# Graph message-passing layer with residual and two layer norms as one five-engine raw kernel: ring-buffered gathers, pairwise duplicate merging, scatter-add, then a pipelined normalisation pass

A Trainium2 kernel in raw Bass, reviewed for correctness before it was run.

## The reference

~~~python
import numpy as np
import jax
import jax.numpy as jnp
def _softmax(x, axis=-1):
    return jax.nn.softmax(x, axis=axis)
def _gelu(x):
    return jax.nn.gelu(x, approximate=True)
def _silu(x):
    return jax.nn.silu(x)
def _sigmoid(x):
    return jax.nn.sigmoid(x)
def _layernorm(x, axis=-1, eps=1e-05):
    m = jnp.mean(x, axis=axis, keepdims=True)
    v = jnp.var(x, axis=axis, keepdims=True)
    return (x - m) / jnp.sqrt(v + eps)
def _scatter_add(tgt, idx, src, axis=0):
    return tgt.at[idx].add(src)
def _segment_sum(src, seg, n):
    return jax.ops.segment_sum(src, seg, n)
kernel_name = 'mk_gnn_resnorm_d1_gnn_r64_caf647'
def setup_inputs(seed: int=0):
    np.random.seed(seed)
    _w = jnp.asarray
    def _rec_inputs():
        import jax
        import jax.numpy as jnp
        _gk = jax.random.key(seed)
        x = -0.0007083 + 1.001 * jax.random.normal(jax.random.fold_in(_gk, 1), (100000, 48), jnp.float32)
        src = jax.random.randint(jax.random.fold_in(_gk, 2), (25000,), 0, 100000, jnp.int32)
        dst = jax.random.randint(jax.random.fold_in(_gk, 3), (25000,), 0, 100000, jnp.int32)
        _o = jnp.argsort(dst, stable=True)
        src = src[_o]
        dst = dst[_o]
        edge_attr_40 = jax.random.uniform(jax.random.fold_in(_gk, 12), (25000, 40), jnp.float32, 0.0, 1)
        edge_weight = jax.random.uniform(jax.random.fold_in(_gk, 14), (25000,), jnp.float32, 0.0, 6.99999)
        node_type_119 = jax.random.randint(jax.random.fold_in(_gk, 15), (100000,), 0, 119, jnp.int32)
        node_vec = jax.random.uniform(jax.random.fold_in(_gk, 16), (100000,), jnp.float32, 0.0, 1.49999)
        return (x, src, dst, edge_attr_40, edge_weight, node_type_119, node_vec)
    x, src, dst, edge_attr_40, edge_weight, node_type_119, node_vec = _rec_inputs()
    def _L0_gnn_setup():
        import jax, jax.numpy as jnp
        import numpy as np
        CUTOFF = 6.0
        LN_EPS = 1e-05
        key = jax.random.key(seed)
        ks = jax.random.split(key, 16)
        N, E, H, R, NEL, G = (50000, 12500, 48, 40, 119, 32)
        inp = {'h': jax.random.normal(ks[0], (N, H), jnp.float32), 'edge_index': jax.random.randint(ks[1], (2, E), 0, N, jnp.int64), 'edge_attr': jax.random.uniform(ks[2], (E, R), jnp.float32), 'distances': jax.random.uniform(ks[3], (E,), jnp.float32) * 7.0, 'atom_z': jax.random.randint(ks[4], (N,), 0, NEL, jnp.int64), 'node_mult': jax.random.uniform(ks[5], (N,), jnp.float32) + 0.5, 'batch': jnp.zeros((N,), jnp.int64), 'W1': jax.random.normal(ks[6], (H, R), jnp.float32) / np.sqrt(R), 'b1': jax.random.normal(ks[7], (H,), jnp.float32) * 0.01, 'W2': jax.random.normal(ks[8], (H, H), jnp.float32) / np.sqrt(H), 'b2': jax.random.normal(ks[9], (H,), jnp.float32) * 0.01, 'emb': jax.random.normal(ks[10], (NEL, G), jnp.float32) * 0.01, 'adaptW': jax.random.normal(ks[11], (G, G), jnp.float32) * 0.01, 'gamma': jnp.ones((H,), jnp.float32), 'beta': jnp.zeros((H,), jnp.float32)}
        return inp
    _L0_gnn_all = _L0_gnn_setup()
    _L0_gnn_in = {k: v for k, v in _L0_gnn_all.items() if k in ('W1', 'b1', 'W2', 'b2', 'emb', 'adaptW', 'gamma', 'beta')}
    del _L0_gnn_all
    return {'x': x, 'src': src, 'dst': dst, 'edge_attr_40': edge_attr_40, 'edge_weight': edge_weight, 'node_type_119': node_type_119, 'node_vec': node_vec, 'L0_gnn_W1': _L0_gnn_in['W1'], 'L0_gnn_b1': _L0_gnn_in['b1'], 'L0_gnn_W2': _L0_gnn_in['W2'], 'L0_gnn_b2': _L0_gnn_in['b2'], 'L0_gnn_emb': _L0_gnn_in['emb'], 'L0_gnn_adaptW': _L0_gnn_in['adaptW'], 'L0_gnn_gamma': _L0_gnn_in['gamma'], 'L0_gnn_beta': _L0_gnn_in['beta']}
def reference(x, src, dst, edge_attr_40, edge_weight, node_type_119, node_vec, L0_gnn_W1, L0_gnn_b1, L0_gnn_W2, L0_gnn_b2, L0_gnn_emb, L0_gnn_adaptW, L0_gnn_gamma, L0_gnn_beta):
    import jax
    import jax.numpy as jnp
    def _L0_gnn_ref(h, edge_index, edge_attr, distances, atom_z, node_mult, batch, W1, b1, W2, b2, emb, adaptW, gamma, beta):
        import jax, jax.numpy as jnp
        import numpy as np
        CUTOFF = 6.0
        LN_EPS = 1e-05
        src, dst = (edge_index[0], edge_index[1])
        N = h.shape[0]
        gate = jax.nn.silu(edge_attr @ W1.T + b1) @ W2.T + b2
        ei = emb[atom_z[src]]
        ej = emb[atom_z[dst]]
        adapt_logit = jnp.sum(ei * (ej @ adaptW.T), axis=-1, keepdims=True)
        gate = gate + adapt_logit
        cw = jnp.where(distances < CUTOFF, 0.5 * (jnp.cos(jnp.pi * distances / CUTOFF) + 1.0), 0.0)
        mj = node_mult[dst]
        msg = gate * h[dst] * (cw * mj)[:, None]
        agg = jax.ops.segment_sum(msg, src, num_segments=N)
        tot = jax.ops.segment_sum(mj, src, num_segments=N)
        agg = agg / jnp.clip(tot, 1e-08, None)[:, None]
        x = h + agg
        mu = jnp.mean(x, axis=-1, keepdims=True)
        var = jnp.mean(jnp.square(x - mu), axis=-1, keepdims=True)
        return (x - mu) / jnp.sqrt(var + LN_EPS) * gamma + beta
    edge_index = jnp.stack([src, dst])
    batch0 = jnp.zeros((100000,), jnp.int32)
    x = _layernorm(x + _L0_gnn_ref(x, edge_index, edge_attr_40, edge_weight, node_type_119, node_vec, batch0, L0_gnn_W1, L0_gnn_b1, L0_gnn_W2, L0_gnn_b2, L0_gnn_emb, L0_gnn_adaptW, L0_gnn_gamma, L0_gnn_beta), axis=-1)
    return x
_drawn_inputs = setup_inputs
def setup_inputs(seed=0):
    import zlib
    import numpy as np
    out = dict(_drawn_inputs(seed))
    spreads = {'L0_gnn_gamma': (1.0, 0.2), 'L0_gnn_beta': (0.0, 0.1)}
    factors = {'node_vec': 64.0,
     'L0_gnn_b1': 64.0,
     'L0_gnn_b2': 45.691,
     'L0_gnn_emb': 64.0,
     'L0_gnn_adaptW': 64.0}
    for name, (base, spread) in spreads.items():
        noise = np.random.default_rng([zlib.crc32(name.encode()), seed]).standard_normal(out[name].shape)
        drawn = base * np.exp(spread * noise) if base else spread * noise
        out[name] = jnp.asarray(drawn.astype(out[name].dtype))
    for name, factor in factors.items():
        out[name] = (out[name] * factor).astype(out[name].dtype)
    return out
~~~

## The kernel

A first version; none has passed the check yet.

The kernel keeps centred node features resident in SBUF and streams 25,000 edges in 49 chunks of four 128-edge tiles. Each chunk gathers destination rows and source types, forms the gate and messages, merges duplicate sources over each pair of tiles with mask matmuls, and scatter-adds the first occurrences into a DRAM table. A second phase streams that table in 46 steps of 17 rows per partition. It divides by the weight totals, applies both layer norms and stores the result, reusing the first phase's arena; all synchronisation is by hand-counted semaphores.

~~~python
from contextlib import ExitStack
import concourse.bass as bass
from concourse import mybir
ALU = mybir.AluOpType
ACT = mybir.ActivationFunctionType
BF16 = mybir.dt.bfloat16
F32 = mybir.dt.float32
I32 = mybir.dt.int32
AX_X = mybir.AxisListType.X
P = 128
N = 100000
H = 48
E = 25000
R_ATTR = 40
NZ = 119
G = 32
CUTOFF = 6.0
EPS = 1e-5
TOT_MIN = 1e-8
C = 4
EC = C * P
NCH = -(-E // EC)
EPAD = NCH * EC
NT = NCH * C
RING = 4
PEEL = RING + 1
assert (NCH - PEEL) % RING == 0
W = H + 2
S = H + 1
TRASH = N
PAD_ROW = N + 2 * P
SUM_J = 784
SUM_ROWS = P * SUM_J
CLEAR_J = 28
CLEAR_REP = 4
assert SUM_ROWS > PAD_ROW and SUM_J % (CLEAR_J * CLEAR_REP) == 0
NJ = N // P
REST = N - NJ * P
XJ = NJ + 1
CJ = 17
NST = XJ // CJ
assert NST * CJ == XJ
X_PARTS = 4
def gnn_resnorm(nc, x, table, src_row, cols, src_col, weight, attr, node_z, w1, b1, w2, b2, emb_t, adapt_t,
                gamma, beta, out):
    sums = nc.dram_tensor("sums", (SUM_ROWS, S), F32, kind="Internal").ap()
    ctx = ExitStack()
    with ctx:
        def sb(name, shape, dt):
            return ctx.enter_context(nc.sbuf_tensor(name, shape, dt))
        def sem(name):
            return ctx.enter_context(nc.semaphore(name))
        def bank(name):
            return ctx.enter_context(nc.psum_tensor(name, [P, 512], F32))
        xc = sb("xc", [P, XJ, H], F32)
        arena = sb("arena", [P, 8 * CJ * H + 2 * CJ], F32)
        at = [0]
        def carve(n):
            at[0] += n
            assert at[0] <= 8 * CJ * H + 2 * CJ
            return arena[:, at[0] - n:at[0]]
        row = [carve(EC).bitcast(I32) for _ in range(2)]
        att = [carve(EC) for _ in range(2)]
        hid = [carve(EC) for _ in range(2)]
        clear = carve(CLEAR_J * S)
        mask = [carve(2 * 3 * P) for _ in range(2)]
        at[0] = 0
        agg_t = [carve(CJ * S).rearrange("p (j c) -> p j c", c=S) for _ in range(2)]
        y_t = [carve(CJ * H).rearrange("p (j c) -> p j c", c=H) for _ in range(2)]
        z_t = [carve(CJ * H).rearrange("p (j c) -> p j c", c=H) for _ in range(2)]
        sq1 = carve(CJ * H).rearrange("p (j c) -> p j c", c=H)
        sq2 = carve(CJ * H).rearrange("p (j c) -> p j c", c=H)
        col = [sb(f"col{r}", [P, 2 * C], I32) for r in range(RING)]
        zg = [sb(f"zg{r}", [P, C], I32) for r in range(RING)]
        tg = [sb(f"tg{r}", [P, C, W], F32) for r in range(RING)]
        idx = [sb(f"idx{r}", [P, C], I32) for r in range(RING)]
        zb = [sb(f"zb{q}", [P, C], BF16) for q in range(2)]
        onehot = [sb(f"onehot{q}", [P, EC], BF16) for q in range(2)]
        gated = [sb(f"gated{q}", [P, C, H], F32) for q in range(2)]
        msg = sb("msg", [P, C, H], F32)
        rhs = [sb(f"rhs{q}", [P, C, S], F32) for q in range(2)]
        agg = [sb(f"agg{q}", [P, C, S], F32) for q in range(2)]
        cnt = sb("cnt", [P, C], F32)
        moved = sb("moved", [P, C], F32)
        wj = sb("wj", [P, C], F32)
        wb = sb("wb", [P, C], F32)
        wj_a = [sb(f"wj_a{q}", [P, C], F32) for q in range(2)]
        wb_a = [sb(f"wb_a{q}", [P, C], F32) for q in range(2)]
        adapt = sb("adapt", [P, C], F32)
        picked = sb("picked", [P, C, NZ], BF16)
        msum = sb("msum", [P, C, 1], F32)
        xsum = sb("xsum", [P, 2 * CJ, 1], F32)
        srci = sb("srci", [P, NT], I32)
        srcf = sb("srcf", [P, NT], F32)
        trash = sb("trash", [P, NT], F32)
        cw = sb("cw", [P, NT], F32)
        wt = sb("wt", [P, NT], F32)
        ph = sb("ph", [P, NT], F32)
        ti = sb("ti", [P, NT], I32)
        tf = sb("tf", [P, NT], F32)
        tri = sb("tri", [P, 2 * P], F32)
        ident = sb("ident", [P, P], BF16)
        lane = sb("lane", [P, 1], F32)
        types = sb("types", [P, NZ], F32)
        w1s = sb("w1s", [R_ATTR, H], F32)
        b1s = sb("b1s", [H, 1], F32)
        w2s = sb("w2s", [H + 1, H], F32)
        embs = sb("embs", [G, NZ], F32)
        adps = sb("adps", [G, G], F32)
        vts = sb("vts", [G, NZ], F32)
        pair = [sb(f"pair{n}", [NZ, NZ], BF16) for n in range(3)]
        prest = sb("prest", [NZ, NZ], F32)
        gam = sb("gam", [P, 1, H], F32)
        bet = sb("bet", [P, 1, H], F32)
        bsum = sb("bsum", [P, 1, 1], F32)
        eps = sb("eps", [P, 1], F32)
        rt = sb("rt", [P, CJ, 1], F32)
        ss = [sb(f"ss{n}", [P, CJ, 1], F32) for n in range(2)]
        sd = [sb(f"sd{n}", [P, CJ, 1], F32) for n in range(2)]
        rs = [sb(f"rs{n}", [P, CJ, 1], F32) for n in range(2)]
        vsum = sb("vsum", [P, CJ, 1], F32)
        p_type, p_hid, p_gate, p_pair, p_agg = (bank(n) for n in ("p_type", "p_hid", "p_gate", "p_pair", "p_agg"))
        s_w = sem("s_w")
        s_x = sem("s_x")
        s_clear = sem("s_clear")
        s_zero = sem("s_zero")
        s_col = [sem(f"s_col{r}") for r in range(RING)]
        s_row = [sem(f"s_row{q}") for q in range(2)]
        s_tg = [sem(f"s_tg{r}") for r in range(RING)]
        s_zg = [sem(f"s_zg{r}") for r in range(RING)]
        s_sc = sem("s_sc")
        s_pool = sem("s_pool")
        s_pe = sem("s_pe")
        s_cst = sem("s_cst")
        s_xpad = sem("s_xpad")
        s_set = sem("s_set")
        s_vt = sem("s_vt")
        s_pair0 = sem("s_pair0")
        s_sin = sem("s_sin")
        s_zb = sem("s_zb")
        s_bc = sem("s_bc")
        s_oh = sem("s_oh")
        s_aa = sem("s_aa")
        s_ad = sem("s_ad")
        s_g1 = sem("s_g1")
        s_si = sem("s_si")
        s_g2 = sem("s_g2")
        s_wj = sem("s_wj")
        s_wb = sem("s_wb")
        s_gp = sem("s_gp")
        s_mask = sem("s_mask")
        s_moved = sem("s_moved")
        s_idx = sem("s_idx")
        s_m1 = sem("s_m1")
        s_m2 = sem("s_m2")
        s_msg = sem("s_msg")
        s_ag = sem("s_ag")
        s_ev = sem("s_ev")
        s_xs = sem("s_xs")
        s_xd = sem("s_xd")
        s_agg = [sem(f"s_agg{q}") for q in range(2)]
        s_out = [sem(f"s_out{q}") for q in range(2)]
        s_rm = sem("s_rm")
        s_rt = sem("s_rt")
        s_t = sem("s_t")
        s_z1 = sem("s_z1")
        s_y = sem("s_y")
        s_q1 = sem("s_q1")
        s_s1 = sem("s_s1")
        s_d1 = sem("s_d1")
        s_r1 = sem("s_r1")
        s_u = sem("s_u")
        s_v = sem("s_v")
        s_vs = sem("s_vs")
        s_vc = sem("s_vc")
        s_z2 = sem("s_z2")
        s_q2 = sem("s_q2")
        s_s2 = sem("s_s2")
        s_d2 = sem("s_d2")
        s_r2 = sem("s_r2")
        s_o = sem("s_o")
        SETUP_DMAS = 12
        block = ctx.enter_context(nc.Block())
        def chunks(eng, body):
            for c in range(PEEL):
                body(c, c)
            with eng.Fori(0, (NCH - PEEL) // RING) as i:
                for k in range(RING):
                    body(i * RING + (PEEL + k), PEEL + k)
        def uses(c, first, ring):
            return (c - first % ring) // ring + 1 if isinstance(c, int) else None
        def nth(c, first, ring, each):
            if isinstance(c, int):
                return (c // ring + 1) * each
            return (c - first % ring) * (each // ring) + each
        @block.sync
        def _(sp):
            def load(c, f):
                r, q = f % RING, f % 2
                if f >= RING:
                    sp.wait_ge(s_msg, c - (RING - 1))
                sp.dma_start(col[r][:, :], cols[bass.ds(c, 1)].rearrange("a p k -> (a p) k")).then_inc(s_col[r], 16)
                if f >= 2:
                    sp.wait_ge(s_mask, c - 1)
                    sp.wait_ge(s_g1, c - 1)
                sp.dma_start(row[q][:, :], src_row[bass.ds(c, 1), :].partition_broadcast(P).rearrange("p a k -> p (a k)")).then_inc(s_row[q], 16)
                sp.dma_start(att[q][0:R_ATTR, :], attr[bass.ds(c, 1)].rearrange("a r k -> (a r) k")).then_inc(s_row[q], 16)
            chunks(sp, load)
            def rows(t, k):
                return t[0:NJ * P, :].rearrange("(p j) c -> p (j c)", p=P)[:, bass.ds(k, 1)]
            for q in range(2):
                pass
            sp.wait_ge(s_sc, NCH * 2 * 32)
            def fetch(k, f):
                q = f % 2
                if f >= 2:
                    sp.wait_ge(s_t, k - 1)
                sp.dma_start(agg_t[q], sums[0:NJ * P, :].rearrange("(p j) c -> p j c", p=P)[:, bass.ds(k * CJ, CJ), :]
                             ).then_inc(s_agg[q], 16)
            def store(k, f):
                q = f % 2
                sp.wait_ge(s_o, k + 1)
                sp.dma_start(out[0:NJ * P, :].rearrange("(p j) c -> p j c", p=P)[:, bass.ds(k * CJ, CJ), :], z_t[q]
                             ).then_inc(s_out[q], 16)
            fetch(0, 0)
            fetch(1, 1)
            fetch(2, 2)
            store(0, 0)
            with sp.Fori(0, (NST - 4) // 2) as i:
                for k in range(2):
                    fetch(i * 2 + (3 + k), 3 + k)
                    store(i * 2 + (1 + k), 1 + k)
            last = NST - 1
            q = last % 2
            sp.wait_ge(s_t, last - 1)
            sp.dma_start(agg_t[q][:, 0:CJ - 1, :], sums[0:NJ * P, :].rearrange("(p j) c -> p j c", p=P)[:, last * CJ:NJ, :]).then_inc(s_agg[q], 16)
            sp.dma_start(agg_t[q][0:REST, CJ - 1, :], sums[NJ * P:N, :]).then_inc(s_agg[q], 16)
            for k in range(NST - 3, NST - 1):
                store(k, k)
            sp.wait_ge(s_o, NST)
            sp.dma_start(out[0:NJ * P, :].rearrange("(p j) c -> p j c", p=P)[:, last * CJ:NJ, :], z_t[q][:, 0:CJ - 1, :]).then_inc(s_out[q], 16)
            sp.dma_start(out[NJ * P:N, :], z_t[q][0:REST, CJ - 1, :]).then_inc(s_out[q], 16)
            sp.wait_ge(s_out[0], 16 * ((NST + 1) // 2) + (16 if q == 0 else 0))
            sp.wait_ge(s_out[1], 16 * (NST // 2) + (16 if q == 1 else 0))
        @block.gpsimd
        def _(pool):
            nc.gpsimd.memset(clear, 0.0).then_inc(s_clear, 1)
            nc.gpsimd.memset(tri[:, :], 1.0).then_inc(s_cst, 1)
            nc.gpsimd.memset(ident[:, :], 0.0).then_inc(s_cst, 1)
            nc.gpsimd.iota(lane[:, :], [[0, 1]], base=0, channel_multiplier=1,
                           allow_small_or_imprecise_dtypes=True).then_inc(s_cst, 1)
            nc.gpsimd.iota(types[:, :], [[1, NZ]], base=0, channel_multiplier=0,
                           allow_small_or_imprecise_dtypes=True).then_inc(s_cst, 1)
            nc.gpsimd.iota(trash[:, :].rearrange("p (g b) -> p g b", b=2), [[0, NT // 2], [P, 2]], base=TRASH,
                           channel_multiplier=1, allow_small_or_imprecise_dtypes=True).then_inc(s_cst, 1)
            pool.wait_ge(s_cst, 5)
            nc.gpsimd.affine_select(out=tri[:, P:2 * P], in_=tri[:, P:2 * P], compare_op=ALU.is_ge, fill=0.0,
                                    base=0, pattern=[[-1, P]], channel_multiplier=1).then_inc(s_cst, 1)
            nc.gpsimd.affine_select(out=ident[:, :], in_=ident[:, :], compare_op=ALU.not_equal, fill=1.0,
                                    base=0, pattern=[[-1, P]], channel_multiplier=1).then_inc(s_cst, 1)
            def gather(c, f, ts):
                r = f % RING
                if 0 in ts:
                    pool.wait_ge(s_col[r], nth(c, f, RING, 16))
                    if f >= RING:
                        pool.wait_ge(s_msg, c - (RING - 1))
                pool.sem_inc(s_pool, 1)
                for t in ts:
                    pool.indirect_dma_start(tg[r][:, t, :], None, table, bass.IndirectOffsetOnAxis(
                        ap=col[r][:, C + t:C + t + 1], axis=0)).then_inc(s_tg[r], 16)
                    pool.indirect_dma_start(zg[r][:, t:t + 1], None, node_z, bass.IndirectOffsetOnAxis(
                        ap=col[r][:, t:t + 1], axis=0)).then_inc(s_zg[r], 16)
            def scatter(c, f, g):
                r, q = f % RING, f % 2
                if g == 0:
                    pool.wait_ge(s_ev, c + 1)
                    pool.wait_ge(s_idx, c + 1)
                if not (f == 0 and g == 0):
                    pool.wait_ge(s_sc, c * 64 + 32 * g)
                else:
                    pool.wait_ge(s_zero, 16 * (SUM_J // (CLEAR_J * CLEAR_REP)))
                pool.sem_inc(s_pool, 1)
                for t in (2 * g, 2 * g + 1):
                    pool.indirect_dma_start(sums, bass.IndirectOffsetOnAxis(ap=idx[r][:, t:t + 1], axis=0),
                                            agg[q][:, t, :], None, compute_op=ALU.add).then_inc(s_sc, 16)
            LAG = 3
            def turn(c, f):
                gather(c, f, (0, 1))
                if f >= LAG:
                    scatter(c - LAG, f - LAG, 0)
                gather(c, f, (2, 3))
                if f >= LAG:
                    scatter(c - LAG, f - LAG, 1)
            chunks(pool, turn)
            for c in range(NCH - LAG, NCH):
                scatter(c, c, 0)
                scatter(c, c, 1)
            def mean(k, f):
                q = f % 2
                pool.wait_ge(s_rt, k + 1)
                if f >= 2:
                    pool.wait_ge(s_vc, k - 1)
                nc.gpsimd.tensor_tensor(y_t[q], agg_t[q][:, :, 0:H], rt[:, :, :].broadcast_to([P, CJ, H]), ALU.mult).then_inc(s_t, 1)
                if f >= 2:
                    pool.wait_ge(s_out[q], nth2(k, f) - 16)
                nc.gpsimd.tensor_tensor(z_t[q], xc[:, bass.ds(k * CJ, CJ), :], bet[:, :, :].broadcast_to([P, CJ, H]), ALU.add).then_inc(s_z1, 1)
            def nth2(k, f):
                if isinstance(k, int):
                    return (k // 2 + 1) * 16
                return (k - f % 2) * 8 + 16
            def first_norm(k, f):
                q = f % 2
                pool.wait_ge(s_r1, k + 1)
                nc.gpsimd.tensor_tensor(y_t[q], y_t[q], rs[0][:, :, :].broadcast_to([P, CJ, H]), ALU.mult).then_inc(s_u, 1)
            def last_norm(k, f):
                q = f % 2
                pool.wait_ge(s_r2, k + 1)
                nc.gpsimd.tensor_tensor(z_t[q], z_t[q], rs[1][:, :, :].broadcast_to([P, CJ, H]), ALU.mult).then_inc(s_o, 1)
            def step(k, f):
                mean(k, f)
                if f >= 1:
                    last_norm(k - 1, f - 1)
                first_norm(k, f)
            pool.wait_ge(s_xd, NCH - PEEL + 1)
            for k in range(4):
                step(k, k)
            with pool.Fori(0, (NST - 4) // 2) as i:
                for k in range(2):
                    step(i * 2 + (4 + k), 4 + k)
            last_norm(NST - 1, NST - 1)
        @block.scalar
        def _(act):
            act.dma_start(srci[:, :], src_col).then_inc(s_w, 16)
            act.dma_start(wt[:, :], weight).then_inc(s_w, 16)
            act.dma_start(embs[:, :], emb_t).then_inc(s_w, 16)
            act.dma_start(adps[:, :], adapt_t).then_inc(s_w, 16)
            act.dma_start(w1s[:, :], w1).then_inc(s_w, 16)
            act.dma_start(b1s[:, :], b1).then_inc(s_w, 16)
            act.dma_start(w2s[0:H, :], w2).then_inc(s_w, 16)
            act.dma_start(w2s[H:H + 1, :], b2).then_inc(s_w, 16)
            act.dma_start(gam[:, 0, :], gamma.partition_broadcast(P).rearrange("p a k -> p (a k)")).then_inc(s_w, 16)
            act.dma_start(bet[:, 0, :], beta.partition_broadcast(P).rearrange("p a k -> p (a k)")).then_inc(s_w, 16)
            act.wait_ge(s_clear, 1)
            big = CLEAR_J * CLEAR_REP
            zeros = clear.rearrange("p (a k) -> p a k", a=1).broadcast_to([P, CLEAR_REP, CLEAR_J * S])
            for n in range(SUM_J // big):
                act.dma_start(sums.rearrange("(p j) c -> p (j c)", p=P)[:, n * big * S:(n + 1) * big * S].rearrange(
                    "p (a k) -> p a k", a=CLEAR_REP), zeros).then_inc(s_zero, 16)
            act.wait_ge(s_xpad, 1)
            step = -(-NJ // X_PARTS)
            for n in range(X_PARTS):
                a, b = n * step, min(NJ, (n + 1) * step)
                act.dma_start(xc[:, a:b, :], x[0:NJ * P, :].rearrange("(p j) c -> p j c", p=P)[:, a:b, :]).then_inc(s_x, 16)
            act.dma_start(xc[0:REST, NJ, :], x[NJ * P:N, :]).then_inc(s_x, 16)
            act.wait_ge(s_set, 10)
            nc.scalar.activation(tf[:, :], ph[:, :], ACT.Sin, scale=6.283185).then_inc(s_sin, 1)
            act.wait_ge(s_w, 16 * 10)
            def chunk(c, f, tail=False):
                q = f % 2
                if not tail:
                    act.wait_ge(s_g1, c + 1)
                    if f >= 2:
                        act.wait_ge(s_g2, c - 1)
                    nc.scalar.activation(hid[q][0:H, :], p_hid[0:H, 0:EC], ACT.Silu, bias=b1s[:, :]).then_inc(s_si, 1)
                if f >= 1:
                    act.wait_ge(s_ag, c)
                    if f >= 3:
                        act.wait_ge(s_sc, (c - 2) * 64)
                    nc.scalar.activation(agg[1 - q][:, :, :].rearrange("p t k -> p (t k)"), p_agg[:, 0:C * S], ACT.Copy).then_inc(s_ev, 1)
                if not tail:
                    act.wait_ge(s_g2, c + 1)
                    act.wait_ge(s_wb, c + 1)
                    if f >= 2:
                        act.wait_ge(s_m1, c - 1)
                    for t in range(C):
                        last = nc.scalar.activation(gated[q][:, t, :], p_gate[:, t * H:(t + 1) * H], ACT.Identity,
                                                    scale=wj_a[q][:, t:t + 1], bias=wb_a[q][:, t:t + 1])
                    last.then_inc(s_gp, 1)
            chunks(act, chunk)
            chunk(NCH, NCH, tail=True)
            def step_a(k, f):
                q = f % 2
                act.wait_ge(s_y, k + 1)
                if f >= 1:
                    act.wait_ge(s_s1, k)
                nc.scalar.activation(sq1, y_t[q], ACT.Square).then_inc(s_q1, 1)
            def step_b(k, f):
                q = f % 2
                act.wait_ge(s_z2, k + 1)
                if f >= 1:
                    act.wait_ge(s_s2, k)
                nc.scalar.activation(sq2, z_t[q], ACT.Square).then_inc(s_q2, 1)
            def root_a(k, f):
                act.wait_ge(s_s1, k + 1)
                if f >= 1:
                    act.wait_ge(s_r1, k)
                nc.scalar.activation(sd[0][:, :, :], ss[0][:, :, :], ACT.Sqrt, scale=1.0 / H, bias=eps[:, :]).then_inc(s_d1, 1)
            def root_b(k, f):
                act.wait_ge(s_s2, k + 1)
                if f >= 1:
                    act.wait_ge(s_r2, k)
                nc.scalar.activation(sd[1][:, :, :], ss[1][:, :, :], ACT.Sqrt, scale=1.0 / H, bias=eps[:, :]).then_inc(s_d2, 1)
            def step(k, f):
                if f >= 1:
                    step_b(k - 1, f - 1)
                step_a(k, f)
                if f >= 1:
                    root_b(k - 1, f - 1)
                root_a(k, f)
            for k in range(4):
                step(k, k)
            with act.Fori(0, (NST - 4) // 2) as i:
                for k in range(2):
                    step(i * 2 + (4 + k), 4 + k)
            step_b(NST - 1, NST - 1)
            root_b(NST - 1, NST - 1)
        @block.vector
        def _(dve):
            done = [0]
            def link(ins):
                done[0] += 1
                ins.then_inc(s_set, 1)
                dve.wait_ge(s_set, done[0])
            V = nc.vector
            V.memset(xc[:, NJ, :], 0.0).then_inc(s_xpad, 1)
            V.memset(eps[:, :], EPS)
            for q in range(2):
                link(V.memset(hid[q][0:H + 1, :], 1.0))
            dve.wait_ge(s_w, 16 * 10)
            link(V.tensor_scalar(ph[:, :], wt[:, :], 1.0 / (2 * CUTOFF), None, ALU.mult))
            link(V.tensor_copy(ti[:, :], ph[:, :]))
            link(V.tensor_copy(tf[:, :], ti[:, :]))
            link(V.scalar_tensor_tensor(ph[:, :], ph[:, :], 0.25, tf[:, :], ALU.add, ALU.subtract))
            link(V.tensor_scalar(tf[:, :], ph[:, :], 0.5, None, ALU.is_gt))
            link(V.tensor_tensor(ph[:, :], ph[:, :], tf[:, :], ALU.subtract))
            link(V.tensor_scalar(tf[:, :], ph[:, :], -0.5, None, ALU.is_lt))
            link(V.tensor_tensor(ph[:, :], ph[:, :], tf[:, :], ALU.add))
            assert done[0] == 10
            link(V.tensor_copy(srcf[:, :], srci[:, :]))
            dve.wait_ge(s_cst, 7)
            link(V.tensor_tensor(trash[:, :], trash[:, :], srcf[:, :], ALU.subtract))
            link(V.reduce_sum(bsum[:, :, :], bet[:, :, :], axis=AX_X))
            link(V.scalar_tensor_tensor(bet[:, :, :], bsum[:, :, :].broadcast_to([P, 1, H]), -1.0 / H, bet[:, :, :], ALU.mult, ALU.add))
            dve.wait_ge(s_sin, 1)
            link(V.tensor_scalar(tf[:, :], tf[:, :], 0.5, 0.5, ALU.mult, ALU.add))
            link(V.scalar_tensor_tensor(cw[:, :], wt[:, :], CUTOFF, tf[:, :], ALU.is_lt, ALU.mult))
            dve.wait_ge(s_vt, 1)
            link(V.tensor_copy(vts[:, :], p_hid[0:G, 0:NZ]))
            s_vts = done[0]
            dve.wait_ge(s_pair0, 1)
            link(V.tensor_copy(prest[:, :], p_pair[0:NZ, 0:NZ]))
            for n in range(3):
                link(V.tensor_copy(pair[n][:, :], prest[:, :]))
                if n < 2:
                    link(V.tensor_tensor(prest[:, :], prest[:, :], pair[n][:, :], ALU.subtract))
            assert done[0] == SET_TOTAL and s_vts == SET_VTS
            def chunk(c, f, tail=False):
                r, q = f % RING, f % 2
                if not tail:
                    dve.wait_ge(s_zg[r], nth(c, f, RING, 64))
                    V.tensor_copy(zb[q][:, :], zg[r][:, :]).then_inc(s_zb, 1)
                    dve.wait_ge(s_row[q], nth(c, f, 2, 32))
                    if f >= 2:
                        dve.wait_ge(s_ag, c - 1)
                    if f >= 1:
                        dve.wait_ge(s_moved, c)
                    for g in range(2):
                        for b in range(2):
                            t = 2 * g + b
                            last = V.scalar_tensor_tensor(
                                mask[q][:, g * 3 * P + b * P:g * 3 * P + b * P + (b + 1) * P],
                                row[q][:, 2 * g * P:(2 * g + b + 1) * P], srcf[:, bass.ds(c * C + t, 1)],
                                tri[:, (1 - b) * P:2 * P], ALU.is_equal, ALU.mult, accum_out=cnt[:, t:t + 1])
                    last.then_inc(s_mask, 1)
                    if f >= PEEL:
                        lo = (c - PEEL) * CJ
                        if f == PEEL:
                            dve.wait_ge(s_x, 16 * (X_PARTS + 1))
                        V.reduce_sum(xsum[:, 0:CJ, :], xc[:, bass.ds(lo, CJ), :], axis=AX_X).then_inc(s_xs, 1)
                    dve.wait_ge(s_bc, c + 1)
                    if f >= 2:
                        dve.wait_ge(s_aa, c - 1)
                    V.tensor_scalar(onehot[q][:, :], p_type[:, 0:EC], lane[:, :], None, ALU.is_equal).then_inc(s_oh, 1)
                    dve.wait_ge(s_mask, c + 1)
                    V.scalar_tensor_tensor(moved[:, :], cnt[:, :], 1.5, trash[:, bass.ds(c * C, C)],
                                           ALU.is_gt, ALU.mult).then_inc(s_moved, 1)
                if f >= 1:
                    pr = (f - 1) % RING
                    dve.wait_ge(s_gp, c)
                    V.tensor_tensor(msg[:, :, :], gated[1 - q][:, :, :], tg[pr][:, :, 0:H], ALU.mult).then_inc(s_m1, 1)
                if not tail:
                    if f >= PEEL:
                        dve.wait_ge(s_xs, c - (PEEL - 1))
                        V.scalar_tensor_tensor(xc[:, bass.ds(lo, CJ), :], xsum[:, 0:CJ, :].broadcast_to([P, CJ, H]), -1.0 / H,
                                               xc[:, bass.ds(lo, CJ), :], ALU.mult, ALU.add).then_inc(s_xd, 1)
                    dve.wait_ge(s_moved, c + 1)
                    if f >= RING:
                        dve.wait_ge(s_sc, (c - (RING - 1)) * 64)
                    V.tensor_tensor(idx[r][:, :], moved[:, :], srcf[:, bass.ds(c * C, C)], ALU.add).then_inc(s_idx, 1)
                if f >= 1:
                    dve.wait_ge(s_m1, c)
                    V.reduce_sum(msum[:, :, :], msg[:, :, :], axis=AX_X).then_inc(s_m2, 1)
                if not tail:
                    dve.wait_ge(s_tg[r], nth(c, f, RING, 64))
                    if f >= 2:
                        dve.wait_ge(s_gp, c - 1)
                    V.tensor_tensor(wj_a[q][:, :], cw[:, bass.ds(c * C, C)], tg[r][:, :, H], ALU.mult).then_inc(s_wj, 1)
                if f >= 1:
                    if f >= 3:
                        dve.wait_ge(s_ag, c - 2)
                    V.tensor_copy(rhs[1 - q][:, :, H], tg[pr][:, :, H])
                    dve.wait_ge(s_m2, c)
                    V.scalar_tensor_tensor(rhs[1 - q][:, :, 0:H], msum[:, :, :].broadcast_to([P, C, H]), -1.0 / H,
                                           msg[:, :, :], ALU.mult, ALU.add).then_inc(s_msg, 1)
                if not tail:
                    dve.wait_ge(s_aa, c + 1)
                    for t in range(C):
                        last = V.scalar_tensor_tensor(picked[:, t, :], types[:, :], tg[r][:, t, H + 1:H + 2].bitcast(I32),
                                                      p_pair[:, t * NZ:(t + 1) * NZ], ALU.is_equal, ALU.mult,
                                                      accum_out=adapt[:, t:t + 1])
                    last.then_inc(s_ad, 1)
                    dve.wait_ge(s_ad, c + 1)
                    V.tensor_tensor(wb_a[q][:, :], wj_a[q][:, :], adapt[:, :], ALU.mult).then_inc(s_wb, 1)
            chunks(dve, chunk)
            chunk(NCH, NCH, tail=True)
            lo = (NCH - PEEL) * CJ
            V.reduce_sum(xsum[:, :, :], xc[:, lo:XJ, :], axis=AX_X).then_inc(s_xs, 1)
            dve.wait_ge(s_xs, NCH - PEEL + 1)
            V.scalar_tensor_tensor(xc[:, lo:XJ, :], xsum[:, :, :].broadcast_to([P, XJ - lo, H]), -1.0 / H,
                                   xc[:, lo:XJ, :], ALU.mult, ALU.add).then_inc(s_xd, 1)
            def scale(k, f):
                q = f % 2
                if isinstance(k, int):
                    dve.wait_ge(s_agg[q], (k // 2 + 1) * 16 + (16 if k == NST - 1 else 0))
                else:
                    dve.wait_ge(s_agg[q], (k - f % 2) * 8 + 16)
                if f >= 1:
                    dve.wait_ge(s_t, k)
                V.tensor_scalar(rt[:, :, :], agg_t[q][:, :, H:S], TOT_MIN, None, ALU.max).then_inc(s_rm, 1)
                dve.wait_ge(s_rm, k + 1)
                V.reciprocal(rt[:, :, :], rt[:, :, :]).then_inc(s_rt, 1)
            def residual(k, f):
                q = f % 2
                dve.wait_ge(s_u, k + 1)
                V.tensor_tensor(y_t[q], y_t[q], gam[:, :, :].broadcast_to([P, CJ, H]), ALU.mult).then_inc(s_v, 1)
                dve.wait_ge(s_v, k + 1)
                V.reduce_sum(vsum[:, :, :], y_t[q], axis=AX_X).then_inc(s_vs, 1)
                dve.wait_ge(s_z1, k + 1)
                V.tensor_tensor(z_t[q], z_t[q], y_t[q], ALU.add).then_inc(s_vc, 1)
                dve.wait_ge(s_vs, k + 1)
                dve.wait_ge(s_vc, k + 1)
                V.scalar_tensor_tensor(z_t[q], vsum[:, :, :].broadcast_to([P, CJ, H]), -1.0 / H, z_t[q],
                                       ALU.mult, ALU.add).then_inc(s_z2, 1)
            def sum_b(k, f):
                dve.wait_ge(s_q2, k + 1)
                V.reduce_sum(ss[1][:, :, :], sq2, axis=AX_X).then_inc(s_s2, 1)
            def step(k, f):
                q = f % 2
                scale(k, f)
                if f >= 1:
                    residual(k - 1, f - 1)
                dve.wait_ge(s_t, k + 1)
                V.tensor_tensor(y_t[q], y_t[q], xc[:, bass.ds(k * CJ, CJ), :], ALU.add).then_inc(s_y, 1)
                if f >= 1:
                    sum_b(k - 1, f - 1)
                dve.wait_ge(s_q1, k + 1)
                V.reduce_sum(ss[0][:, :, :], sq1, axis=AX_X).then_inc(s_s1, 1)
                if f >= 1:
                    dve.wait_ge(s_d2, k)
                    if f >= 2:
                        dve.wait_ge(s_o, k - 1)
                    V.reciprocal(rs[1][:, :, :], sd[1][:, :, :]).then_inc(s_r2, 1)
                dve.wait_ge(s_d1, k + 1)
                if f >= 1:
                    dve.wait_ge(s_u, k)
                V.reciprocal(rs[0][:, :, :], sd[0][:, :, :]).then_inc(s_r1, 1)
            for k in range(4):
                step(k, k)
            with dve.Fori(0, (NST - 4) // 2 - 1) as i:
                for k in range(2):
                    step(i * 2 + (4 + k), 4 + k)
            for k in range(NST - 2, NST):
                step(k, k)
            k = NST - 1
            residual(k, k)
            sum_b(k, k)
            dve.wait_ge(s_d2, k + 1)
            dve.wait_ge(s_o, k)
            V.reciprocal(rs[1][:, :, :], sd[1][:, :, :]).then_inc(s_r2, 1)
        @block.tensor
        def _(pe):
            mm = nc.tensor.matmul
            pe.wait_ge(s_w, 16 * 10)
            mm(p_hid[0:G, 0:NZ], adps[:, :], embs[:, :], start=True, stop=True).then_inc(s_vt, 1)
            pe.wait_ge(s_set, SET_VTS)
            mm(p_pair[0:NZ, 0:NZ], embs[:, :], vts[:, :], start=True, stop=True).then_inc(s_pair0, 1)
            pe.wait_ge(s_set, SET_TOTAL)
            pe.wait_ge(s_cst, 7)
            def chunk(c, f, tail=False):
                q = f % 2
                if not tail:
                    pe.wait_ge(s_row[q], nth(c, f, 2, 32))
                    if f >= 1:
                        pe.wait_ge(s_si, c)
                    pe.sem_inc(s_pe, 1)
                    mm(p_hid[0:H, 0:EC], w1s[:, :], att[q][0:R_ATTR, :], start=True, stop=True).then_inc(s_g1, 1)
                    pe.wait_ge(s_zb, c + 1)
                    if f >= 1:
                        pe.wait_ge(s_oh, c)
                    for t in range(C):
                        last = mm(p_type[:, t * P:(t + 1) * P], zb[q][:, t:t + 1].broadcast_to([P, P]), ident[:, :],
                                  start=True, stop=True)
                    last.then_inc(s_bc, 1)
                    pe.wait_ge(s_oh, c + 1)
                    if f >= 1:
                        pe.wait_ge(s_ad, c)
                    for t in range(C):
                        for n in range(3):
                            last = mm(p_pair[:, t * NZ:(t + 1) * NZ], onehot[q][0:NZ, t * P:(t + 1) * P], pair[n][:, :],
                                      start=(n == 0), stop=(n == 2))
                    last.then_inc(s_aa, 1)
                    pe.wait_ge(s_si, c + 1)
                    if f >= 1:
                        pe.wait_ge(s_gp, c)
                    for t in range(C):
                        last = mm(p_gate[:, t * H:(t + 1) * H], hid[q][0:H + 1, t * P:(t + 1) * P], w2s[:, :],
                                  start=True, stop=True)
                    last.then_inc(s_g2, 1)
                if f >= 1:
                    pe.wait_ge(s_msg, c)
                    if f >= 2:
                        pe.wait_ge(s_ev, c - 1)
                    m, v = mask[1 - q], rhs[1 - q]
                    for g in range(2):
                        o = g * 3 * P
                        t = 2 * g
                        mm(p_agg[:, t * S:(t + 1) * S], m[:, o:o + P], v[:, t, :], start=True, stop=False)
                        mm(p_agg[:, t * S:(t + 1) * S], m[:, o + P:o + 2 * P], v[:, t + 1, :], start=False, stop=True)
                        last = mm(p_agg[:, (t + 1) * S:(t + 2) * S], m[:, o + 2 * P:o + 3 * P], v[:, t + 1, :],
                                  start=True, stop=True)
                    last.then_inc(s_ag, 1)
            chunks(pe, chunk)
            chunk(NCH, NCH, tail=True)
SET_VTS = 17
SET_TOTAL = 23
def kernel(x, src, dst, edge_attr_40, edge_weight, node_type_119, node_vec, L0_gnn_W1, L0_gnn_b1, L0_gnn_W2, L0_gnn_b2,
           L0_gnn_emb, L0_gnn_adaptW, L0_gnn_gamma, L0_gnn_beta):
    import numpy as np
    import concourse.bacc as bacc
    from concourse.bass_utils import run_bass_kernel_spmd
    def padded(a, fill):
        rows = np.full((EPAD - E,) + a.shape[1:], fill, a.dtype)
        return np.concatenate([np.asarray(a), rows])
    x = np.asarray(x)
    table = np.empty((N, W), np.float32)
    table[:, 0:H] = x
    table[:, H] = np.asarray(node_vec)
    table.view(np.int32)[:, H + 1] = np.asarray(node_type_119)
    src_p = padded(src, PAD_ROW)
    src_g = padded(src, 0)
    dst_p = padded(dst, 0)
    cols = np.concatenate([a.reshape(NCH, C, P).transpose(0, 2, 1) for a in (src_g, dst_p)], axis=2)
    arrays = {
        "in_x": x,
        "in_table": table,
        "in_src_row": src_p.reshape(NCH, EC),
        "in_cols": cols,
        "in_src_col": src_p.reshape(NT, P).T,
        "in_weight": padded(edge_weight, 0).reshape(NT, P).T,
        "in_attr": padded(edge_attr_40, 0).reshape(NCH, EC, R_ATTR).transpose(0, 2, 1),
        "in_node_z": np.asarray(node_type_119).reshape(N, 1),
        "in_w1": np.asarray(L0_gnn_W1).T,
        "in_b1": np.asarray(L0_gnn_b1).reshape(H, 1),
        "in_w2": np.asarray(L0_gnn_W2).T,
        "in_b2": np.asarray(L0_gnn_b2).reshape(1, H),
        "in_emb_t": np.asarray(L0_gnn_emb).T,
        "in_adapt_t": np.asarray(L0_gnn_adaptW).T,
        "in_gamma": np.asarray(L0_gnn_gamma).reshape(1, H),
        "in_beta": np.asarray(L0_gnn_beta).reshape(1, H),
    }
    arrays = {k: np.ascontiguousarray(a) for k, a in arrays.items()}
    nc = bacc.Bacc("TRN2", target_bir_lowering=False, num_devices=1)
    args = [nc.dram_tensor(k, a.shape, mybir.dt.from_np(a.dtype), kind="ExternalInput").ap() for k, a in arrays.items()]
    out = nc.dram_tensor("out", (N, H), F32, kind="ExternalOutput").ap()
    gnn_resnorm(nc, *args, out)
    r = run_bass_kernel_spmd(nc, [arrays], core_ids=[0])
    return r.results[0]["out"]
~~~

## The check

The check is the build for the chip, then a run in the instruction-level simulator with its race detector on. The run must end, and the outputs must be finite and agree with the reference within bounds. The ways it can end:

A. it passes
B. a data race: two accesses to the same memory (SBUF, PSUM or DRAM) that nothing orders, a PSUM bank conflict among them
C. a semaphore race: a wait that different increments can meet, or an increment or clear that is not ordered with a wait and can change what the wait sees
D. deadlock or hang: instructions wait on each other for ever, whether the build finds the cycle, the simulator stops, or the run times out
E. NaN or inf turns up in an output or on the way
F. wrong values: finite, but they differ from the reference by more than the check allows
G. a read of memory that was never written or still holds another tile's data, or an access out of bounds
H. the build refuses the kernel: no space, an operand or instruction that the hardware rules do not allow, or a check of the builder such as low-precision accumulation
I. the chip stops the program with an error

## The review, before the run

**Sizes.** `xc` takes 150,144 bytes and `arena` 26,248. The remaining tensors need about 24 KB, so the total is near 200 KB against roughly 208 KiB usable. The first carve uses 5,980 columns and the second exactly 6,562, the limit. Five PSUM banks are used.

**Loop counts.** `NCH` is 49, with 5 peeled chunks and 11×4 looped. `NST` is 46:
- Pool and ACT run 4+42 steps.
- DVE runs 4+40+2.
- SP fetches 0–2, 3–44 and 45, and stores 0, 1–42, 43–44 and 45.
- The final waits of 368 and 384 match 23 and 24 stores.

**Setup counts.** The `link` calls reach 10 before Sin, 17 at `vts` and 23 at the end, matching the asserts and PE's waits. `s_w` gets ten DMAs, `s_x` five, `s_zero` seven and `s_cst` seven.

**Edge-phase reuse.**
- `col`, `tg` and `zg`: `s_msg >= c-3` follows every reader of chunk c-4. Those readers first waited for the full 64 on `s_tg` and `s_zg`.
- `row` and `att`: guarded by `s_mask` and `s_g1` at c-1. Both consumers wait for all 32 of `s_row`.
- `mask` and `rhs`: `s_ag`. `hid`: `s_g2`. `gated`: `s_m1`. `wj_a` and `wb_a`: `s_gp`.
- `agg`: ACT waits `(c - 2) * 64` on `s_sc`, so chunk c-3 has been scattered. `idx`: `(c - 3) * 64` covers chunk c-4.
- The unsignalled copy into `rhs[..., H]` precedes the `s_msg` instruction on the same in-order engine. `wj_a` is covered by `s_ad` in the same way, and so is reuse of `xsum`.

**PSUM.** Each bank's next write waits for its reader: `s_si`, `s_oh`, `s_ad`, `s_gp` or `s_ev`. In `p_agg` each two-matmul group closes before the next `start=True`, so the bank-wide bit clear described on the Trainium skill's PSUM page harms no open sum.

**Deadlock.** ACT in body c needs the scatter of c-3, which Pool issues in turn c. That needs `s_ev` and `s_idx` at c-2. In phase two `mean(k)` needs `store(k-2)`. SP issues that store after `fetch(k)`, which needs only `mean(k-2)`. No cycle appears.

**Arena hand-over.** SP waits for 3,136 on `s_sc`. The last scatter waits on `s_ev` and `s_idx`, which follow all mask, row, `att` and `hid` reads. The zeroing DMAs that read `clear` finish before the first scatter.

**Scatter.** `cnt` counts equal sources up to and including the edge over its pair of tiles. Later occurrences go to `N + b*P + p`, giving 256 distinct trash rows. The first padded edge goes to 100256, inside 100352 rows. The two in-flight scatters therefore touch disjoint rows, and the next pair waits for both.

**Uninitialised data.** `xc[32:, 781]` is zeroed before the x loads. The unloaded part of the last `agg_t[1]` column holds step 43's finite values and is never stored. The ones row of `hid` is set by memset.

**Numerics.** The Sin argument stays within ±3.1415925 whichever way the int cast rounds. Types up to 118 are exact in bf16, and `pair` is split into three bf16 parts. Centring x, the messages, beta and the gamma product separately equals the reference means. Empty nodes give 0 times 1e8, which is 0.

**Least trusted place.** The paired accumulating scatters into `sums` deserve the least trust. They are correct by their actual rows, but a detector that takes the whole tensor as the target would call them unordered.

Next is the build: the mask's scalar `srcf[:, bass.ds(c * C + t, 1)]` has a register-held offset, and `picked` takes an int32 pointer scalar. The Trainium skill's page on DVE scalar operands allows int32 there, but no page settles the register-held offset.

A 58%, B 12%, C 3%, D 4%, E 2%, F 6%, G 3%, H 11%, I 1%

Forecast: A

## The result

The version passed the check.

## Why

The pass agrees with the counts in the code. No earlier try and no run with a part left out is shown, so each reason below comes from reading. Every broken variant named is not run.

**Accumulating scatters.** `pool.wait_ge(s_sc, c * 64 + 32 * g)` holds each pair of scatters until all earlier pairs have landed, so a multiple of 32 on `s_sc` always means complete pairs. Within a pair, the mask counts equal sources at or before each edge, and `ALU.is_gt, ALU.mult` moves every later occurrence to row `N + b*P + p`. The pair then names each real row at most once, and its trash rows are 256 different ones. Merging over one tile only would let two scatters add into one row at the same time.

**`agg` and `idx`.** ACT's `act.wait_ge(s_sc, (c - 2) * 64)` covers the scatter of c-3, the last user of that half of `agg`. DVE's `(c - (RING - 1)) * 64` covers c-4, the last user of that `idx`. A threshold one chunk lower would let the evacuation overwrite rows that a DMA may still be reading.

**Shared DMA semaphores.** `row` and `att` share `s_row[q]`, and both consumers wait for multiples of 32. In the loop `nth` gives (5-1)·16+32 = 96 at c = 5, the third use of q = 1. At c = 9 the `s_tg[1]` threshold is (9-1)·16+64 = 192, the third use of that slot. The next transfers on these semaphores wait for `s_mask` and `s_g1`, or for `s_msg`, which follow the full counts.

**PSUM.** In `p_agg` the `start=True, stop=False` matmul is followed at once by its partner, before another `start=True` touches the bank. Interleaving the two groups would lose the open sum, since the PSUM page says that a first matmul clears the accumulate bits of the whole bank in the quadrants it writes, here all four. `pe.wait_ge(s_ev, c - 1)` protects the evacuation.

**Arena reuse.** `sp.wait_ge(s_sc, NCH * 2 * 32)` waits for 3,136, which is all 49 chunks. Pool's first write into the second layout waits on `s_rt`, which depends on SP's fetch. Without that wait the fetch, whose two buffers cover arena columns 0 to 1665, could land on `row` and `att` data still in use, and it could read unfinished sums.

**Second phase.**
- `agg_t`: `fetch` waits `s_t >= k - 1`, so the read of `agg_t` in `mean(k-2)` is done. The last step's 384 on `s_agg[1]` equals 22 fetches plus the two final DMAs.
- `y_t` waits for `s_vc >= k - 1`, and `z_t` for the store of k-2.
- `rt`, `rs[0]` and `rs[1]` are rewritten only after `s_t`, `s_u` and `s_o` show their Pool readers done.

**Numbers.** Row indices are integers below 2^24, so `moved + srcf` gives exact rows. The pair table is split into three bf16 parts. Centring `x`, the messages, `beta` and the gamma product replaces the two explicit means.

**Not settled.** The pass shows that the two scatters in flight were accepted. It does not show whether that is because their rows differ or because the detector treats such DMAs leniently. It gives neither the error margin nor the slack in any wait.

## On a chip

The Trainium skill's pages on ScalarE say that its functions are table fits with their own errors, so the margin of Sin, Silu and Sqrt on a chip is open. The DMA page says that an accumulating DMA loses another write to the same bytes landing between its read and its write. The code avoids that with distinct rows and full semaphore waits, but no chip run is shown.

## The review in hindsight

The forecast was right. The deciding step was treating the two scatters in flight by their rows: "The two in-flight scatters therefore touch disjoint rows, and the next pair waits for both." The review backed it with the 256 trash rows and the padding row 100256, and named the remaining doubt, a detector that takes the whole tensor as target. That doubt did not come true.

The arena hand-over was also closed with a number, 3,136, and a chain from the last scatter back to the mask and `hid` reads.

One real gap remains. The second phase was checked for loop counts, deadlock and the hand-over, but the reuse guards of `y_t`, `rt`, `rs`, `ss`, `sd`, `sq1` and `sq2` were not traced one by one. They hold: `rs[1]`, for example, is rewritten after `dve.wait_ge(s_o, k - 1)`, which shows `last_norm(k-2)` done. Pass was therefore forecast with part of the kernel unexamined in writing.

The build doubt over a register-held scalar offset was stated as open, and the pass settles it for this build.

## What to carry to other kernels

Where several accumulating DMAs are in flight, check that their destination rows are distinct across all of them, discarded and padded rows included, and that the next group waits for the full count. Where DMAs share a semaphore, work out the looped threshold for a real trip and confirm that no later increment can fill in for a missing one. When a scratch area gets a second layout, find the waits that follow every read and write of the first, then trace each buffer of the second with the same care.
